# A change to a kernel

A Trainium2 kernel in Tile for eight cores. Each change is traced through the code before it is run; then its result is given, and at the end why.

## The reference

~~~python
import numpy as np
import jax
import jax.numpy as jnp
def _softmax(x, axis=-1):
    return jax.nn.softmax(x, axis=axis)
def _gelu(x):
    return jax.nn.gelu(x, approximate=True)
def _silu(x):
    return jax.nn.silu(x)
def _sigmoid(x):
    return jax.nn.sigmoid(x)
def _layernorm(x, axis=-1, eps=1e-05):
    m = jnp.mean(x, axis=axis, keepdims=True)
    v = jnp.var(x, axis=axis, keepdims=True)
    return (x - m) / jnp.sqrt(v + eps)
def _scatter_add(tgt, idx, src, axis=0):
    return tgt.at[idx].add(src)
def _segment_sum(src, seg, n):
    return jax.ops.segment_sum(src, seg, n)
kernel_name = 'mk_rec_standalone_d1_rec_r8_d2d4fa'
def setup_float32(seed: int=0):
    np.random.seed(seed)
    _w = jnp.asarray
    def _rec_inputs():
        import jax
        import jax.numpy as jnp
        _rk = jax.random.key(0)
        r_x = -0.000292821 + 1.00034 * jax.random.normal(jax.random.fold_in(_rk, 1), (512, 64, 64), jnp.float32)
        return r_x
    r_x = _rec_inputs()
    def _L0_rec_setup():
        import jax, jax.numpy as jnp
        import numpy as np
        B, F, D = (1024, 64, 64)
        key = jax.random.key(0)
        ks = jax.random.split(key, 7)
        return {'x': jax.random.normal(ks[0], (B, F, D), dtype=jnp.float32), 'W1': jax.random.normal(ks[1], (F, F * F), dtype=jnp.float32) * 0.02, 'b1': jax.random.normal(ks[2], (F,), dtype=jnp.float32) * 0.02, 'W2': jax.random.normal(ks[3], (F, F * F), dtype=jnp.float32) * 0.02, 'b2': jax.random.normal(ks[4], (F,), dtype=jnp.float32) * 0.02, 'Wfc': jax.random.normal(ks[5], (1, 2 * F), dtype=jnp.float32) * 0.02, 'bfc': jax.random.normal(ks[6], (1,), dtype=jnp.float32) * 0.02}
    _L0_rec_all = _L0_rec_setup()
    _L0_rec_in = {k: v for k, v in _L0_rec_all.items() if k in ('W1', 'b1', 'W2', 'b2', 'Wfc', 'bfc')}
    del _L0_rec_all
    return {'r_x': r_x, 'L0_rec_W1': _L0_rec_in['W1'], 'L0_rec_b1': _L0_rec_in['b1'], 'L0_rec_W2': _L0_rec_in['W2'], 'L0_rec_b2': _L0_rec_in['b2'], 'L0_rec_Wfc': _L0_rec_in['Wfc'], 'L0_rec_bfc': _L0_rec_in['bfc']}
def reference_float32(r_x, L0_rec_W1, L0_rec_b1, L0_rec_W2, L0_rec_b2, L0_rec_Wfc, L0_rec_bfc):
    import jax
    import jax.numpy as jnp
    def _L0_rec_ref(x, W1, b1, W2, b2, Wfc, bfc):
        import jax, jax.numpy as jnp
        import numpy as np
        B, F, D = (1024, 64, 64)
        b_, f0, d = x.shape
        x0 = x[:, :, None, :]
        h = x
        xs = []
        for W, b in ((W1, b1), (W2, b2)):
            z = (x0 * h[:, None, :, :]).reshape(b_, f0 * f0, d)
            h = jax.nn.relu(jnp.einsum('oc,bcd->bod', W, z) + b[None, :, None])
            xs.append(h)
        pooled = jnp.sum(jnp.concatenate(xs, axis=1), axis=2)
        return pooled @ Wfc.T + bfc
    y = _L0_rec_ref(r_x, L0_rec_W1, L0_rec_b1, L0_rec_W2, L0_rec_b2, L0_rec_Wfc, L0_rec_bfc)
    return y
_drawn_inputs = setup_float32
def setup_float32(seed=0):
    import zlib
    import numpy as np
    out = dict(_drawn_inputs(seed))
    spreads = {}
    factors = {'L0_rec_b2': 4.598}
    for name, (base, spread) in spreads.items():
        noise = np.random.default_rng([zlib.crc32(name.encode()), seed]).standard_normal(out[name].shape)
        drawn = base * np.exp(spread * noise) if base else spread * noise
        out[name] = jnp.asarray(drawn.astype(out[name].dtype))
    for name, factor in factors.items():
        out[name] = (out[name] * factor).astype(out[name].dtype)
    return out
def setup_inputs():
    return {k: jnp.asarray(v).astype(jnp.bfloat16) for k, v in setup_float32(0).items()}
def reference(**inputs):
    out = reference_float32(**{k: v.astype(jnp.float32) for k, v in inputs.items()})
    return jax.tree.map(lambda v: v.astype(jnp.bfloat16), out)
~~~

## The kernel

This version passes the check below.

~~~python
import contextlib
import ml_dtypes
import numpy as np
import concourse.bass as bass
import concourse.tile as tile
from concourse import mybir
BF = mybir.dt.bfloat16
F32 = mybir.dt.float32
AF = mybir.ActivationFunctionType
ALU = mybir.AluOpType
ET = mybir.EngineType
CHUNKS = [(0, 0, 128)] + [(k, 256 * k, 256) for k in range(1, 8)] + [(0, 128, 128)]
NCH = len(CHUNKS)
POOL_TILES = (2, 2, 2, 2)
BATCH_A = ((0, 1), (2, 3))
BATCH_C = ((0, 2), (1, 3))
BATCH_D = ((0, 3), (1, 2))
def input_shard_spec():
    return {"r_x": (("core_a", "core_b", "hbm"), None, None)}
def off_rows(c, cp, a2):
    return [(16 * c + 8 * a2 + r, 16 * cp + q) for q in range(16) for r in range(8)]
def within_rows(grp, part):
    o = 32 * grp
    if part == 0:
        return [(o + 16 * c + u, o + 16 * c + 8 + v) for c in range(2) for u in range(8) for v in range(8)]
    rows = [(o + 16 * c + 8 * h + u, o + 16 * c + 8 * h + 4 + v)
            for h in range(2) for c in range(2) for u in range(4) for v in range(4)]
    rows += [(o + 16 * c + 4 * m + u, o + 16 * c + 4 * m + 2 + v)
             for u in range(2) for c in range(2) for m in range(4) for v in range(2)]
    rows += [(o + 2 * m, o + 2 * m + 1) for m in range(16)]
    return rows + [None] * 16
def tiles():
    ts = [off_rows(*BATCH_A[g], a2) for g in range(2) for a2 in range(2)]
    ts += [within_rows(g, p) for g in range(2) for p in range(2)]
    ts += [off_rows(*BATCH_C[g], a2) for g in range(2) for a2 in range(2)]
    ts += [off_rows(*BATCH_D[g], a2) for g in range(2) for a2 in range(2)]
    return ts
def constants():
    ts = tiles()
    sel4 = np.zeros((4, 32, 4, 128), np.float32)
    sel2 = np.zeros((2, 64, 8, 128), np.float32)
    selt = np.zeros((128, 16, 64), np.float32)
    for t, rows in enumerate(ts):
        for m, pr in enumerate(rows):
            for i in pr or ():
                selt[m, t, i] = -1.0
                if t >= 8:
                    sel2[:, i, t - 8, m] = 1.0
                else:
                    grp, kind = (t // 2) % 2, 2 * (t // 4) + t % 2
                    sel4[grp::2, i - 32 * grp, kind, m] = 1.0
    bf = ml_dtypes.bfloat16
    ident = np.concatenate([np.eye(64), np.eye(64)], 0)
    return (sel4.reshape(128, 4, 128).astype(bf), sel2.reshape(128, 8, 128).astype(bf),
            selt.astype(bf), ident.astype(bf))
def kernel(tc, ins, outs):
    nc = tc.nc
    x, W1, b1, W2, b2, Wfc, bfc = (ins[k] for k in (
        "r_x", "L0_rec_W1", "L0_rec_b1", "L0_rec_W2", "L0_rec_b2", "L0_rec_Wfc", "L0_rec_bfc"))
    out = outs[0]
    sel4_d, sel2_d, selt_d, id_d = (
        nc.inline_tensor(v, name=n) for v, n in zip(constants(), ("sel4_c", "sel2_c", "selt_c", "id_c")))
    with contextlib.ExitStack() as es:
        cp = es.enter_context(tc.sbuf_pool(name="const", bufs=1))
        xp = es.enter_context(tc.sbuf_pool(name="xp", bufs=3))
        hp = es.enter_context(tc.sbuf_pool(name="hp", bufs=3))
        zp = es.enter_context(tc.sbuf_pool(name="zp", bufs=3))
        zsp = es.enter_context(tc.sbuf_pool(name="zsp", bufs=8))
        dp = es.enter_context(tc.tile_pool(name="dp", bufs=1, space=bass.MemoryType.DRAM))
        accp = es.enter_context(tc.psum_pool(name="accp", bufs=1))
        sqp = es.enter_context(tc.psum_pool(name="sqp", bufs=3))
        es.enter_context(tc.manual_schedule(engines={ET.PE, ET.Activation, ET.DVE, ET.Pool, ET.SP}))
        xs = cp.tile([128, 2048], BF, name="xs")
        xh = cp.tile([128, 2, 2, 2048], BF, name="xh")
        sel4 = cp.tile([128, 4, 128], BF, name="sel4")
        sel2 = cp.tile([128, 8, 128], BF, name="sel2")
        selt = cp.tile([128, 16, 64], BF, name="selt")
        ident = cp.tile([128, 64], BF, name="ident")
        wn = cp.tile([128, 4096], BF, name="wn")
        wp1 = cp.tile([64, 16, 128], BF, name="wp1")
        wdg = cp.tile([64, 64], BF, name="wdg")
        wp2 = cp.tile([128, 4096], BF, name="wp2")
        w1t = cp.tile([128, 16, 64], BF, name="w1t")
        w1d = cp.tile([128, 4, 64], BF, name="w1d")
        w2t = cp.tile([128, 32, 64], BF, name="w2t")
        wsq = cp.tile([128, 2, 2, 64], BF, name="wsq")
        bias = cp.tile([128, 2], BF, name="bias")
        wf = cp.tile([64, 2], BF, name="wf")
        wfp = cp.tile([64, 2, 15], BF, name="wfp")
        bfct = cp.tile([8, 1], BF, name="bfct")
        y = cp.tile([8, 8], F32, name="y")
        mine = cp.tile([8, 8], BF, name="mine")
        every = cp.tile([8, 8, 8], BF, name="every")
        hall = [cp.tile([64, 2, 2 * n], BF, name=f"hall{k}") for k, (_, _, n) in enumerate(CHUNKS)]
        scr = [dp.tile([8, 8, 2, n], BF, name=f"scr{k}") for k, (_, _, n) in enumerate(CHUNKS)]
        xv = x[:, :, :].rearrange("(g b) i d -> g i b d", g=2)
        def load_xs(eng, c0, n):
            for g in range(2):
                eng.dma_start(xs[64 * g:64 * g + 64, c0:c0 + n].rearrange("i (b d) -> i b d", d=64),
                              xv[g, :, c0 // 64:(c0 + n) // 64, :])
        def store_scr(k):
            _, c0, n = CHUNKS[k]
            for g in range(2):
                nc.sync.dma_start(scr[k][:, :, g, :].rearrange("r a n -> a r n"), xs[64 * g:64 * g + 64, c0:c0 + n])
        X = [None] * NCH
        H = [None] * NCH
        def load_x(k):
            n = CHUNKS[k][2]
            X[k] = xp.tile([128, 8, 2 * n], BF, name="X")
            src = scr[k][:, :, :, :].rearrange("r a g n -> r (a g n)").unsqueeze(0).to_broadcast([16, 8, 16 * n])
            nc.sync.dma_start(X[k][:].rearrange("p a n -> p (a n)"), src)
        def load_xh(eng, c0, n):
            for b in range(2):
                for g in range(2):
                    p0 = 64 * g + 16 * (b + 2)
                    eng.dma_start(xh[:, b, g, c0:c0 + n], xs[p0:p0 + 16, c0:c0 + n].unsqueeze(1).to_broadcast([16, 8, n]))
        load_xs(nc.sync, 0, 128)
        nc.sync.dma_start(wn[0:64, :], W1[:, :])
        load_xs(nc.sync, 256, 256)
        store_scr(0)
        nc.sync.dma_start(sel2[:], sel2_d[:, :, :])
        load_x(0)
        nc.sync.dma_start(wn[64:128, :], W2[:, :])
        store_scr(1)
        load_xs(nc.sync, 512, 1536)
        load_x(1)
        load_xs(nc.sync, 128, 128)
        nc.gpsimd.dma_start(sel4[:], sel4_d[:, :, :])
        nc.gpsimd.dma_start(ident[:], id_d[:, :])
        nc.gpsimd.dma_start(selt[:], selt_d[:, :, :])
        for g in range(2):
            nc.gpsimd.dma_start(bias[64 * g:64 * g + 64, 0:1], b1[:].unsqueeze(1))
        nc.vector.memset(wp1[:, 4:8, :], 0.0)
        nc.vector.memset(wsq[:], 0.0)
        nc.vector.memset(wfp[:], 0.0)
        def flat(base, dims):
            ap = wn[0:64, 0:1]
            return bass.AP(tensor=ap.tensor, offset=ap.offset + base, ap=[list(ap.ap[0])] + [[s, n] for s, n in dims])
        def padd(eng, t, lo, i0, j0, di, dj, shape):
            n = int(np.prod(shape))
            o_ = wp1[:, t:, :].rearrange("o t m -> o (t m)")[:, lo:lo + n]
            nm = "abc"[:len(shape)]
            o_ = o_.rearrange(f"o ({' '.join(nm)}) -> o {' '.join(nm)}", **dict(zip(nm, shape)))
            d1 = [(64 * i + j, s) for i, j, s in zip(di, dj, shape)]
            d2 = [(64 * j + i, s) for i, j, s in zip(di, dj, shape)]
            eng.tensor_tensor(o_, flat(64 * i0 + j0, d1), flat(64 * j0 + i0, d2), op=ALU.add)
        def sym_off(t0, pairs):
            for n_, (c, cp_) in enumerate(pairs):
                padd(nc.vector, t0 + 2 * n_, 0, 16 * c, 16 * cp_, (8, 0, 1), (0, 1, 0), (2, 16, 8))
        def sym_within(eng):
            for g in range(2):
                o = 32 * g
                padd(eng, 4 + 2 * g, 0, o, o + 8, (16, 1, 0), (16, 0, 1), (2, 8, 8))
                for h in range(2):
                    padd(eng, 5 + 2 * g, 32 * h, o + 8 * h, o + 8 * h + 4, (16, 1, 0), (16, 0, 1), (2, 4, 4))
                for u in range(2):
                    padd(eng, 5 + 2 * g, 64 + 16 * u, o + u, o + 2, (16, 4, 0), (16, 4, 1), (2, 4, 2))
                padd(eng, 5 + 2 * g, 96, o, o + 1, (2,), (2,), (16,))
        def prep_w1(half):
            ps = sqp.tile([128, 2, 512], F32, name="sq")
            psv = ps[:, 0, :].rearrange("p (t o) -> p t o", o=64)
            for t in range(8):
                nc.tensor.matmul(psv[:, t, :], lhsT=wp1[:, 8 * half + t, :], rhs=ident[0:64, :], start=True, stop=True)
            nc.vector.tensor_scalar(w1t[:, 8 * half:8 * half + 8, :], psv, 0.5, None, op0=ALU.mult)
            if half:
                nc.vector.tensor_copy(w1d[:], psv[:, 4:8, :])
        def prep_wsq():
            ps = sqp.tile([128, 2, 512], F32, name="sq")
            for g in range(2):
                for v, ts in enumerate((range(12), range(12, 16))):
                    cps = ps[64 * g:64 * g + 64, g, 64 * v:64 * v + 64]
                    for t in ts:
                        nc.tensor.matmul(cps, lhsT=selt[:, t, :], rhs=w1t[:, t, :], start=(t == ts[0]),
                                         stop=(v == 1 and t == ts[-1]))
                    if v == 0:
                        nc.tensor.matmul(cps, lhsT=wdg[:], rhs=ident[0:64, :], start=False, stop=True)
                nc.vector.tensor_copy(wsq[64 * g:64 * g + 64, :, g, :],
                                      ps[64 * g:64 * g + 64, g, 0:128].rearrange("p (v o) -> p v o", v=2))
        def prep_w2_perm(b):
            v2 = wn[64:128, :].rearrange("o (a r b q) -> o a b q r", r=8, a=8, q=16, b=4)
            nc.vector.tensor_copy(
                wp2[64:128, 1024 * b:1024 * b + 1024].rearrange("o (a q r) -> o a q r", a=8, q=16), v2[:, :, b])
        def prep_w2_t(h, eng):
            ps = sqp.tile([128, 2, 512], F32, name="sq")
            psv = ps[:].rearrange("p g n -> p (g n)").rearrange("p (t o) -> p t o", o=64)
            for t in range(16):
                tt = 16 * h + t
                nc.tensor.matmul(psv[:, t, :], lhsT=wp2[64:128, tt * 128:(tt + 1) * 128], rhs=ident[64:128, :],
                                 start=True, stop=True)
            eng(w2t[:, 16 * h:16 * h + 16, :], psv)
        acc1 = [None] * NCH
        acc2 = [None] * NCH
        PS, ZS, XQ, ZD, Z = {}, {}, {}, {}, {}
        def adds(k, bt):
            _, c0, n = CHUNKS[k]
            PS[k, bt] = [sqp.tile([128, 2, 512], F32, name="sq") for _ in range(2)]
            for t2 in range(2):
                if bt < 2:
                    for g in range(2):
                        for grp in range(2):
                            p0 = 64 * g + 32 * grp
                            nc.tensor.matmul(PS[k, bt][g][:, grp, t2 * n:(t2 + 1) * n],
                                             lhsT=sel4[p0:p0 + 32, 2 * bt + t2, :], rhs=xs[p0:p0 + 32, c0:c0 + n],
                                             start=True, stop=True, tile_position=(p0, 0))
                else:
                    for grp in range(2):
                        for g in range(2):
                            nc.tensor.matmul(PS[k, bt][g][:, grp, t2 * n:(t2 + 1) * n],
                                             lhsT=sel2[64 * g:64 * g + 64, 4 * (bt - 2) + 2 * grp + t2, :],
                                             rhs=xs[64 * g:64 * g + 64, c0:c0 + n], start=True, stop=True)
        def squares(k, bt):
            n = CHUNKS[k][2]
            ZS[k, bt] = [zsp.tile([128, 2, 2 * n], BF, name="zs") for _ in range(2)]
            for g in range(2):
                nc.scalar.activation(ZS[k, bt][g][:], PS[k, bt][g][:, :, 0:2 * n], AF.Square)
        def contr1(k, bt):
            n = CHUNKS[k][2]
            if bt == 0:
                acc1[k] = accp.tile([128, 512], F32, name="acc1")
            for grp in range(2):
                for t2 in range(2):
                    for g in range(2):
                        nc.tensor.matmul(acc1[k][64 * g:64 * g + 64, 0:n], lhsT=w1t[:, 4 * bt + 2 * grp + t2, :],
                                         rhs=ZS[k, bt][g][:, grp, t2 * n:(t2 + 1) * n],
                                         start=(bt == 0 and grp == 0 and t2 == 0), stop=False)
        def xsquare(k):
            _, c0, n = CHUNKS[k]
            XQ[k] = zsp.tile([128, n], BF, name="xq", bufs=3)
            nc.vector.tensor_tensor(XQ[k][:], xs[:, c0:c0 + n], xs[:, c0:c0 + n], op=ALU.mult)
        def contr_sq(k, both, stop):
            n = CHUNKS[k][2]
            vs = (0, 1) if both else (0,)
            for v in vs:
                for g in range(2):
                    nc.tensor.matmul(acc1[k][64 * g:64 * g + 64, 0:n], lhsT=wsq[:, v, g, :], rhs=XQ[k][:],
                                     start=False, stop=(stop and v == vs[-1]))
        def direct(k):
            _, c0, n = CHUNKS[k]
            ZD[k] = zsp.tile([128, 4, 2, n], BF, name="zdir", bufs=2)
            for grp, (c, cp_) in enumerate(BATCH_D):
                nc.vector.tensor_tensor(
                    ZD[k][:, 2 * grp:2 * grp + 2], X[k][:, 2 * c:2 * c + 2].rearrange("p a (g n) -> p a g n", g=2),
                    xh[:, cp_ - 2, :, c0:c0 + n].unsqueeze(1).to_broadcast([128, 2, 2, n]), op=ALU.mult)
        def contr_dir(k):
            n = CHUNKS[k][2]
            for t in range(4):
                for g in range(2):
                    nc.tensor.matmul(acc1[k][64 * g:64 * g + 64, 0:n], lhsT=w1d[:, t, :], rhs=ZD[k][:, t, g, :],
                                     start=False, stop=(t == 3))
        def evac(l, k):
            n = CHUNKS[k][2]
            acc = (acc1, acc2)[l][k]
            for g in range(2):
                nc.scalar.activation(hall[k][:, l, g * n:(g + 1) * n], acc[64 * g:64 * g + 64, 0:n], AF.Relu,
                                     bias=bias[64 * g:64 * g + 64, l:l + 1])
        def load_h(k):
            n = CHUNKS[k][2]
            H[k] = hp.tile([128, 4, 2 * n], BF, name="H")
            for b in range(4):
                nc.sync.dma_start(H[k][:, b, :], hall[k][16 * b:16 * b + 16, 0, :].unsqueeze(1).to_broadcast([16, 8, 2 * n]))
        def products(k, b):
            n = CHUNKS[k][2]
            npl = POOL_TILES[b]
            nd = 8 - npl
            zd = zp.tile([128, 8, 2 * n], BF, name="zd")
            zg = zp.tile([128, 2, 2 * n], BF, name="zg")
            Z[k, b] = (zd, zg)
            h = H[k][:, b, :].unsqueeze(1)
            nc.gpsimd.tensor_tensor(zg[:, 0:npl], X[k][:, nd:8], h.to_broadcast([128, npl, 2 * n]), op=ALU.mult)
            nc.vector.tensor_tensor(zd[:, 0:nd], X[k][:, 0:nd], h.to_broadcast([128, nd, 2 * n]), op=ALU.mult)
        def contr2(k, b):
            n = CHUNKS[k][2]
            nd = 8 - POOL_TILES[b]
            if b == 0:
                acc2[k] = accp.tile([128, 512], F32, name="acc2")
            for a in range(8):
                z = Z[k, b][0][:, a] if a < nd else Z[k, b][1][:, a - nd]
                for g in range(2):
                    nc.tensor.matmul(acc2[k][64 * g:64 * g + 64, 0:n], lhsT=w2t[:, b * 8 + a, :],
                                     rhs=z[:, g * n:(g + 1) * n], start=(b == 0 and a == 0), stop=(b == 3 and a == 7))
        def finish1(k):
            evac(0, k)
            load_h(k)
            if k + 2 < NCH:
                store_scr(k + 2)
                load_x(k + 2)
        sym_off(0, BATCH_A)
        sym_within(nc.gpsimd)
        sym_off(8, BATCH_C)
        sym_off(12, BATCH_D)
        nc.vector.tensor_copy(wdg[:], flat(0, [(65, 64)]))
        adds(0, 0)
        squares(0, 0)
        prep_w1(0)
        adds(0, 1)
        squares(0, 1)
        prep_w1(1)
        adds(0, 2)
        squares(0, 2)
        contr1(0, 0)
        contr1(0, 1)
        xsquare(0)
        adds(0, 3)
        squares(0, 3)
        prep_wsq()
        contr1(0, 2)
        contr1(0, 3)
        contr_sq(0, True, True)
        load_xh(nc.gpsimd, 256, 256)
        for g in range(2):
            nc.gpsimd.dma_start(bias[64 * g:64 * g + 64, 1:2], b2[:].unsqueeze(1))
        for l in range(2):
            nc.gpsimd.dma_start(wf[:, l:l + 1], Wfc[0, 64 * l:64 * l + 64].unsqueeze(1))
        nc.gpsimd.dma_start(bfct[:], bfc[:].unsqueeze(0).to_broadcast([8, 1]))
        finish1(0)
        load_xh(nc.sync, 512, 1536)
        load_xh(nc.sync, 128, 128)
        def l1_item(k, s):
            if s < 3:
                adds(k, s)
                squares(k, s)
                if s == 0:
                    xsquare(k)
            else:
                direct(k)
        def l1_contr(k, s):
            if s < 3:
                contr1(k, s)
                if s == 2:
                    contr_sq(k, False, False)
            else:
                contr_dir(k)
                finish1(k)
        for b in range(4):
            prep_w2_perm(b)
        l1_item(1, 0)
        prep_w2_t(0, nc.vector.tensor_copy)
        l1_item(1, 1)
        l1_contr(1, 0)
        prep_w2_t(1, nc.vector.tensor_copy)
        l1_item(1, 2)
        l1_contr(1, 1)
        l1_item(1, 3)
        l1_contr(1, 2)
        prev1, prev2 = (1, 3), None
        for l in range(2):
            nc.vector.tensor_copy(wfp[:, l, 7:8], wf[:, l:l + 1])
        for k in range(NCH):
            for b in range(4):
                if k + 2 < NCH:
                    l1_item(k + 2, b)
                if prev1:
                    l1_contr(*prev1)
                prev1 = (k + 2, b) if k + 2 < NCH else None
                products(k, b)
                if prev2:
                    contr2(*prev2)
                    if prev2[1] == 3:
                        evac(1, prev2[0])
                prev2 = (k, b)
        contr2(*prev2)
        evac(1, prev2[0])
        pl = sqp.tile([128, 2, 512], F32, name="sq")
        seq = [(0, k) for k in range(1, NCH)] + [(0, 0)] + [(1, k) for k in range(NCH)]
        for n_, (l, k) in enumerate(seq):
            row, c0, n = CHUNKS[k]
            o = pl[0:8, 0, :].rearrange("p (g n) -> p g n", g=2)[:, :, c0 % 256:c0 % 256 + n]
            nc.tensor.matmul(o, lhsT=wfp[:, l, 7 - row:15 - row],
                             rhs=hall[k][:, l, :].rearrange("p (g n) -> p g n", g=2),
                             start=(n_ == 0), stop=(n_ == len(seq) - 1))
        nc.vector.tensor_reduce(y[:], pl[0:8, 0, :].rearrange("p (b d) -> p b d", d=64), axis=mybir.AxisListType.X, op=ALU.add)
        nc.vector.tensor_scalar(mine[:], y[:], bfct[:], None, op0=ALU.add)
        with tc.collective(replica_groups=[list(range(8))], shared_outs=[every[:]], sems=1) as cc:
            (recv,) = cc.sems
            cc.remote_dma_broadcast_einops(every[:], mine[:], remote_sem=recv, repeat="R p f -> S p R f")
            cc.wait_inc(recv, 16, acquire=[every[:]])
        nc.sync.dma_start(out[:, 0].rearrange("(rg k b) -> k rg b", k=8, b=4), every[:].rearrange("k r (g b) -> k (r g) b", g=2))
~~~

## The check

Each version is built for the chip and then run in the instruction-level simulator with its race detector on. The run must end, and the outputs must be finite and agree with the reference within bounds. A version can fail by a data race, a semaphore race, a deadlock, NaN or inf, wrong values, a read of memory that it has not written, or a refusal by the build. The simulator fills memory that was never written with NaN and refuses most reads of bytes that still belong to an earlier tile. Tile gives a tile its slot at its first write; tiles of one tag take their slots in the order in which the code first writes them, while other ready work may be reordered; a deadlock over slots is found when the kernel is built.

## Change 1, to the kernel above

~~~diff
--- before.py
+++ after.py
@@ -9,8 +9,10 @@
 AF = mybir.ActivationFunctionType
 ALU = mybir.AluOpType
 ET = mybir.EngineType
-CHUNKS = [(0, 0, 128)] + [(k, 256 * k, 256) for k in range(1, 8)] + [(0, 128, 128)]
+CHUNKS = [(0, 0, 128), (0, 128, 128)] + [(k, 256 * k, 256) for k in range(1, 7)] + [(7, 1792, 128), (7, 1920, 128)]
 NCH = len(CHUNKS)
+C4 = 512
+DIRECT0 = 2
 POOL_TILES = (2, 2, 2, 2)
 BATCH_A = ((0, 1), (2, 3))
 BATCH_C = ((0, 2), (1, 3))
@@ -62,15 +64,16 @@
         nc.inline_tensor(v, name=n) for v, n in zip(constants(), ("sel4_c", "sel2_c", "selt_c", "id_c")))
     with contextlib.ExitStack() as es:
         cp = es.enter_context(tc.sbuf_pool(name="const", bufs=1))
-        xp = es.enter_context(tc.sbuf_pool(name="xp", bufs=3))
+        xp = es.enter_context(tc.sbuf_pool(name="xp", bufs=4))
         hp = es.enter_context(tc.sbuf_pool(name="hp", bufs=3))
-        zp = es.enter_context(tc.sbuf_pool(name="zp", bufs=3))
+        zp = es.enter_context(tc.sbuf_pool(name="zp", bufs=4))
         zsp = es.enter_context(tc.sbuf_pool(name="zsp", bufs=8))
         dp = es.enter_context(tc.tile_pool(name="dp", bufs=1, space=bass.MemoryType.DRAM))
         accp = es.enter_context(tc.psum_pool(name="accp", bufs=1))
         sqp = es.enter_context(tc.psum_pool(name="sqp", bufs=3))
         es.enter_context(tc.manual_schedule(engines={ET.PE, ET.Activation, ET.DVE, ET.Pool, ET.SP}))
         xs = cp.tile([128, 2048], BF, name="xs")
+        xs2 = cp.tile([128, 2048 - C4], BF, name="xs2")
         xh = cp.tile([128, 2, 2, 2048], BF, name="xh")
         sel4 = cp.tile([128, 4, 128], BF, name="sel4")
         sel2 = cp.tile([128, 8, 128], BF, name="sel2")
@@ -85,13 +88,16 @@
         w2t = cp.tile([128, 32, 64], BF, name="w2t")
         wsq = cp.tile([128, 2, 2, 64], BF, name="wsq")
         bias = cp.tile([128, 2], BF, name="bias")
-        wf = cp.tile([64, 2], BF, name="wf")
-        wfp = cp.tile([64, 2, 15], BF, name="wfp")
+        wf = cp.tile([64, 1], BF, name="wf")
+        wf2 = cp.tile([128, 1], BF, name="wf2")
+        wfp = cp.tile([64, 15], BF, name="wfp")
+        wfp2 = cp.tile([128, 2, 15], BF, name="wfp2")
         bfct = cp.tile([8, 1], BF, name="bfct")
         y = cp.tile([8, 8], F32, name="y")
         mine = cp.tile([8, 8], BF, name="mine")
         every = cp.tile([8, 8, 8], BF, name="every")
-        hall = [cp.tile([64, 2, 2 * n], BF, name=f"hall{k}") for k, (_, _, n) in enumerate(CHUNKS)]
+        h1 = [cp.tile([64, 2 * n], BF, name=f"h1_{k}") for k, (_, _, n) in enumerate(CHUNKS)]
+        h2 = [cp.tile([128, n], BF, name=f"h2_{k}") for k, (_, _, n) in enumerate(CHUNKS)]
         scr = [dp.tile([8, 8, 2, n], BF, name=f"scr{k}") for k, (_, _, n) in enumerate(CHUNKS)]
         xv = x[:, :, :].rearrange("(g b) i d -> g i b d", g=2)
         def load_xs(eng, c0, n):
@@ -114,25 +120,23 @@
                 for g in range(2):
                     p0 = 64 * g + 16 * (b + 2)
                     eng.dma_start(xh[:, b, g, c0:c0 + n], xs[p0:p0 + 16, c0:c0 + n].unsqueeze(1).to_broadcast([16, 8, n]))
+        nc.sync.dma_start(wn[0:64, :], W1[:, :])
         load_xs(nc.sync, 0, 128)
-        nc.sync.dma_start(wn[0:64, :], W1[:, :])
+        load_xs(nc.sync, 128, 128)
+        nc.sync.dma_start(wn[64:128, :], W2[:, :])
+        store_scr(0)
         load_xs(nc.sync, 256, 256)
-        store_scr(0)
-        nc.sync.dma_start(sel2[:], sel2_d[:, :, :])
         load_x(0)
-        nc.sync.dma_start(wn[64:128, :], W2[:, :])
-        store_scr(1)
-        load_xs(nc.sync, 512, 1536)
-        load_x(1)
-        load_xs(nc.sync, 128, 128)
         nc.gpsimd.dma_start(sel4[:], sel4_d[:, :, :])
         nc.gpsimd.dma_start(ident[:], id_d[:, :])
+        nc.gpsimd.dma_start(sel2[:], sel2_d[:, :, :])
         nc.gpsimd.dma_start(selt[:], selt_d[:, :, :])
         for g in range(2):
             nc.gpsimd.dma_start(bias[64 * g:64 * g + 64, 0:1], b1[:].unsqueeze(1))
         nc.vector.memset(wp1[:, 4:8, :], 0.0)
         nc.vector.memset(wsq[:], 0.0)
         nc.vector.memset(wfp[:], 0.0)
+        nc.vector.memset(wfp2[:], 0.0)
         def flat(base, dims):
             ap = wn[0:64, 0:1]
             return bass.AP(tensor=ap.tensor, offset=ap.offset + base, ap=[list(ap.ap[0])] + [[s, n] for s, n in dims])
@@ -144,50 +148,51 @@
             d1 = [(64 * i + j, s) for i, j, s in zip(di, dj, shape)]
             d2 = [(64 * j + i, s) for i, j, s in zip(di, dj, shape)]
             eng.tensor_tensor(o_, flat(64 * i0 + j0, d1), flat(64 * j0 + i0, d2), op=ALU.add)
-        def sym_off(t0, pairs):
+        def sym_off(eng, t0, pairs):
             for n_, (c, cp_) in enumerate(pairs):
-                padd(nc.vector, t0 + 2 * n_, 0, 16 * c, 16 * cp_, (8, 0, 1), (0, 1, 0), (2, 16, 8))
-        def sym_within(eng):
-            for g in range(2):
-                o = 32 * g
-                padd(eng, 4 + 2 * g, 0, o, o + 8, (16, 1, 0), (16, 0, 1), (2, 8, 8))
-                for h in range(2):
-                    padd(eng, 5 + 2 * g, 32 * h, o + 8 * h, o + 8 * h + 4, (16, 1, 0), (16, 0, 1), (2, 4, 4))
-                for u in range(2):
-                    padd(eng, 5 + 2 * g, 64 + 16 * u, o + u, o + 2, (16, 4, 0), (16, 4, 1), (2, 4, 2))
-                padd(eng, 5 + 2 * g, 96, o, o + 1, (2,), (2,), (16,))
+                padd(eng, t0 + 2 * n_, 0, 16 * c, 16 * cp_, (8, 0, 1), (0, 1, 0), (2, 16, 8))
+        def sym_within(eng, g):
+            o = 32 * g
+            padd(eng, 4 + 2 * g, 0, o, o + 8, (16, 1, 0), (16, 0, 1), (2, 8, 8))
+            for h in range(2):
+                padd(eng, 5 + 2 * g, 32 * h, o + 8 * h, o + 8 * h + 4, (16, 1, 0), (16, 0, 1), (2, 4, 4))
+            for u in range(2):
+                padd(eng, 5 + 2 * g, 64 + 16 * u, o + u, o + 2, (16, 4, 0), (16, 4, 1), (2, 4, 2))
+            padd(eng, 5 + 2 * g, 96, o, o + 1, (2,), (2,), (16,))
+        def prep_tile():
+            return accp.tile([128, 512], F32, name="acc2")
         def prep_w1(half):
-            ps = sqp.tile([128, 2, 512], F32, name="sq")
-            psv = ps[:, 0, :].rearrange("p (t o) -> p t o", o=64)
+            ps = prep_tile()
+            psv = ps[:].rearrange("p (t o) -> p t o", o=64)
             for t in range(8):
                 nc.tensor.matmul(psv[:, t, :], lhsT=wp1[:, 8 * half + t, :], rhs=ident[0:64, :], start=True, stop=True)
             nc.vector.tensor_scalar(w1t[:, 8 * half:8 * half + 8, :], psv, 0.5, None, op0=ALU.mult)
             if half:
                 nc.vector.tensor_copy(w1d[:], psv[:, 4:8, :])
         def prep_wsq():
-            ps = sqp.tile([128, 2, 512], F32, name="sq")
+            ps = prep_tile()
+            for v, nt in enumerate((12, 16)):
+                for g in range(2):
+                    cps = ps[64 * g:64 * g + 64, 128 * v + 64 * g:128 * v + 64 * g + 64]
+                    nc.tensor.matmul(cps, lhsT=wdg[:], rhs=ident[0:64, :], start=True, stop=False)
+                    for t in range(nt):
+                        nc.tensor.matmul(cps, lhsT=selt[:, t, :], rhs=w1t[:, t, :], start=False, stop=(t == nt - 1))
             for g in range(2):
-                for v, ts in enumerate((range(12), range(12, 16))):
-                    cps = ps[64 * g:64 * g + 64, g, 64 * v:64 * v + 64]
-                    for t in ts:
-                        nc.tensor.matmul(cps, lhsT=selt[:, t, :], rhs=w1t[:, t, :], start=(t == ts[0]),
-                                         stop=(v == 1 and t == ts[-1]))
-                    if v == 0:
-                        nc.tensor.matmul(cps, lhsT=wdg[:], rhs=ident[0:64, :], start=False, stop=True)
-                nc.vector.tensor_copy(wsq[64 * g:64 * g + 64, :, g, :],
-                                      ps[64 * g:64 * g + 64, g, 0:128].rearrange("p (v o) -> p v o", v=2))
-        def prep_w2_perm(b):
+                nc.vector.tensor_copy(
+                    wsq[64 * g:64 * g + 64, :, g, :],
+                    ps[64 * g:64 * g + 64, 0:256].rearrange("p (v g o) -> p v g o", v=2, g=2)[:, :, g, :])
+        def prep_w2_perm(eng, b):
             v2 = wn[64:128, :].rearrange("o (a r b q) -> o a b q r", r=8, a=8, q=16, b=4)
-            nc.vector.tensor_copy(
+            eng.tensor_copy(
                 wp2[64:128, 1024 * b:1024 * b + 1024].rearrange("o (a q r) -> o a q r", a=8, q=16), v2[:, :, b])
-        def prep_w2_t(h, eng):
-            ps = sqp.tile([128, 2, 512], F32, name="sq")
-            psv = ps[:].rearrange("p g n -> p (g n)").rearrange("p (t o) -> p t o", o=64)
-            for t in range(16):
-                tt = 16 * h + t
-                nc.tensor.matmul(psv[:, t, :], lhsT=wp2[64:128, tt * 128:(tt + 1) * 128], rhs=ident[64:128, :],
+        def prep_w2_t(b):
+            ps = prep_tile()
+            psv = ps[:].rearrange("p (t o) -> p t o", o=64)
+            for a in range(8):
+                tt = 8 * b + a
+                nc.tensor.matmul(psv[:, a, :], lhsT=wp2[64:128, tt * 128:(tt + 1) * 128], rhs=ident[64:128, :],
                                  start=True, stop=True)
-            eng(w2t[:, 16 * h:16 * h + 16, :], psv)
+            nc.vector.tensor_copy(w2t[:, 8 * b:8 * b + 8, :], psv)
         acc1 = [None] * NCH
         acc2 = [None] * NCH
         PS, ZS, XQ, ZD, Z = {}, {}, {}, {}, {}
@@ -195,12 +200,13 @@
             _, c0, n = CHUNKS[k]
             PS[k, bt] = [sqp.tile([128, 2, 512], F32, name="sq") for _ in range(2)]
             for t2 in range(2):
-                if bt < 2:
+                if bt < 2 or (bt == 2 and c0 >= C4):
+                    src = xs[:, c0:c0 + n] if bt < 2 else xs2[:, c0 - C4:c0 - C4 + n]
                     for g in range(2):
                         for grp in range(2):
                             p0 = 64 * g + 32 * grp
                             nc.tensor.matmul(PS[k, bt][g][:, grp, t2 * n:(t2 + 1) * n],
-                                             lhsT=sel4[p0:p0 + 32, 2 * bt + t2, :], rhs=xs[p0:p0 + 32, c0:c0 + n],
+                                             lhsT=sel4[p0:p0 + 32, 2 * (bt % 2) + t2, :], rhs=src[p0:p0 + 32, :],
                                              start=True, stop=True, tile_position=(p0, 0))
                 else:
                     for grp in range(2):
@@ -222,18 +228,18 @@
                     for g in range(2):
                         nc.tensor.matmul(acc1[k][64 * g:64 * g + 64, 0:n], lhsT=w1t[:, 4 * bt + 2 * grp + t2, :],
                                          rhs=ZS[k, bt][g][:, grp, t2 * n:(t2 + 1) * n],
-                                         start=(bt == 0 and grp == 0 and t2 == 0), stop=False)
+                                         start=(bt == 0 and grp == 0 and t2 == 0),
+                                         stop=(bt == 3 and grp == 1 and t2 == 1))
         def xsquare(k):
             _, c0, n = CHUNKS[k]
             XQ[k] = zsp.tile([128, n], BF, name="xq", bufs=3)
             nc.vector.tensor_tensor(XQ[k][:], xs[:, c0:c0 + n], xs[:, c0:c0 + n], op=ALU.mult)
-        def contr_sq(k, both, stop):
-            n = CHUNKS[k][2]
-            vs = (0, 1) if both else (0,)
-            for v in vs:
-                for g in range(2):
-                    nc.tensor.matmul(acc1[k][64 * g:64 * g + 64, 0:n], lhsT=wsq[:, v, g, :], rhs=XQ[k][:],
-                                     start=False, stop=(stop and v == vs[-1]))
+        def contr_sq(k):
+            n = CHUNKS[k][2]
+            v = 0 if k >= DIRECT0 else 1
+            for g in range(2):
+                nc.tensor.matmul(acc1[k][64 * g:64 * g + 64, 0:n], lhsT=wsq[:, v, g, :], rhs=XQ[k][:],
+                                 start=False, stop=False)
         def direct(k):
             _, c0, n = CHUNKS[k]
             ZD[k] = zsp.tile([128, 4, 2, n], BF, name="zdir", bufs=2)
@@ -249,15 +255,17 @@
                                      start=False, stop=(t == 3))
         def evac(l, k):
             n = CHUNKS[k][2]
-            acc = (acc1, acc2)[l][k]
-            for g in range(2):
-                nc.scalar.activation(hall[k][:, l, g * n:(g + 1) * n], acc[64 * g:64 * g + 64, 0:n], AF.Relu,
-                                     bias=bias[64 * g:64 * g + 64, l:l + 1])
+            if l == 0:
+                for g in range(2):
+                    nc.scalar.activation(h1[k][:, g * n:(g + 1) * n], acc1[k][64 * g:64 * g + 64, 0:n], AF.Relu,
+                                         bias=bias[64 * g:64 * g + 64, 0:1])
+            else:
+                nc.scalar.activation(h2[k][:], acc2[k][:, 0:n], AF.Relu, bias=bias[:, 1:2])
         def load_h(k):
             n = CHUNKS[k][2]
             H[k] = hp.tile([128, 4, 2 * n], BF, name="H")
             for b in range(4):
-                nc.sync.dma_start(H[k][:, b, :], hall[k][16 * b:16 * b + 16, 0, :].unsqueeze(1).to_broadcast([16, 8, 2 * n]))
+                nc.sync.dma_start(H[k][:, b, :], h1[k][16 * b:16 * b + 16, :].unsqueeze(1).to_broadcast([16, 8, 2 * n]))
         def products(k, b):
             n = CHUNKS[k][2]
             npl = POOL_TILES[b]
@@ -281,42 +289,12 @@
         def finish1(k):
             evac(0, k)
             load_h(k)
+            if k + 1 < NCH:
+                load_x(k + 1)
             if k + 2 < NCH:
                 store_scr(k + 2)
-                load_x(k + 2)
-        sym_off(0, BATCH_A)
-        sym_within(nc.gpsimd)
-        sym_off(8, BATCH_C)
-        sym_off(12, BATCH_D)
-        nc.vector.tensor_copy(wdg[:], flat(0, [(65, 64)]))
-        adds(0, 0)
-        squares(0, 0)
-        prep_w1(0)
-        adds(0, 1)
-        squares(0, 1)
-        prep_w1(1)
-        adds(0, 2)
-        squares(0, 2)
-        contr1(0, 0)
-        contr1(0, 1)
-        xsquare(0)
-        adds(0, 3)
-        squares(0, 3)
-        prep_wsq()
-        contr1(0, 2)
-        contr1(0, 3)
-        contr_sq(0, True, True)
-        load_xh(nc.gpsimd, 256, 256)
-        for g in range(2):
-            nc.gpsimd.dma_start(bias[64 * g:64 * g + 64, 1:2], b2[:].unsqueeze(1))
-        for l in range(2):
-            nc.gpsimd.dma_start(wf[:, l:l + 1], Wfc[0, 64 * l:64 * l + 64].unsqueeze(1))
-        nc.gpsimd.dma_start(bfct[:], bfc[:].unsqueeze(0).to_broadcast([8, 1]))
-        finish1(0)
-        load_xh(nc.sync, 512, 1536)
-        load_xh(nc.sync, 128, 128)
         def l1_item(k, s):
-            if s < 3:
+            if s < 3 or k < DIRECT0:
                 adds(k, s)
                 squares(k, s)
                 if s == 0:
@@ -324,27 +302,65 @@
             else:
                 direct(k)
         def l1_contr(k, s):
-            if s < 3:
+            if s < 3 or k < DIRECT0:
+                if s == 3:
+                    contr_sq(k)
                 contr1(k, s)
-                if s == 2:
-                    contr_sq(k, False, False)
             else:
+                contr_sq(k)
                 contr_dir(k)
+            if s == 3:
                 finish1(k)
-        for b in range(4):
-            prep_w2_perm(b)
+        POOLED = {}
+        def pool_rows(l, k, first=False, last=False):
+            if first:
+                POOLED[0] = sqp.tile([128, 2, 512], F32, name="sq")
+            row, c0, n = CHUNKS[k]
+            o = POOLED[0][0:8, 0, :].rearrange("p (g n) -> p g n", g=2)[:, :, c0 % 256:c0 % 256 + n]
+            if l == 0:
+                nc.tensor.matmul(o, lhsT=wfp[:, 7 - row:15 - row], rhs=h1[k][:].rearrange("p (g n) -> p g n", g=2),
+                                 start=first, stop=last)
+            else:
+                for g in range(2):
+                    nc.tensor.matmul(o[:, g, :], lhsT=wfp2[:, g, 7 - row:15 - row], rhs=h2[k][:],
+                                     start=first, stop=last and g == 1)
+        sym_off(nc.vector, 0, BATCH_A)
+        sym_within(nc.gpsimd, 0)
+        sym_within(nc.vector, 1)
+        sym_off(nc.gpsimd, 12, BATCH_D)
+        sym_off(nc.vector, 8, BATCH_C)
+        nc.vector.tensor_copy(wdg[:], flat(0, [(65, 64)]))
+        for b in (1, 3):
+            prep_w2_perm(nc.gpsimd, b)
+        l1_item(0, 0)
+        l1_item(0, 1)
+        l1_item(0, 2)
+        prep_w1(0)
+        l1_item(0, 3)
+        prep_w1(1)
+        l1_contr(0, 0)
+        l1_contr(0, 1)
+        prep_wsq()
+        store_scr(1)
         l1_item(1, 0)
-        prep_w2_t(0, nc.vector.tensor_copy)
-        l1_item(1, 1)
-        l1_contr(1, 0)
-        prep_w2_t(1, nc.vector.tensor_copy)
-        l1_item(1, 2)
-        l1_contr(1, 1)
-        l1_item(1, 3)
-        l1_contr(1, 2)
+        l1_contr(0, 2)
+        l1_contr(0, 3)
+        for g in range(2):
+            nc.gpsimd.dma_start(bias[64 * g:64 * g + 64, 1:2], b2[:].unsqueeze(1))
+            nc.gpsimd.dma_start(wf2[64 * g:64 * g + 64, :], Wfc[0, 64:128].unsqueeze(1))
+        nc.gpsimd.dma_start(wf[:], Wfc[0, 0:64].unsqueeze(1))
+        nc.gpsimd.dma_start(bfct[:], bfc[:].unsqueeze(0).to_broadcast([8, 1]))
+        for b in (0, 2):
+            prep_w2_perm(nc.vector, b)
+        for s in range(1, 4):
+            prep_w2_t(s - 1)
+            l1_item(1, s)
+            l1_contr(1, s - 1)
+            if s == 1:
+                load_xh(nc.sync, 256, 256)
+                load_xs(nc.sync, 512, 1536)
+        prep_w2_t(3)
         prev1, prev2 = (1, 3), None
-        for l in range(2):
-            nc.vector.tensor_copy(wfp[:, l, 7:8], wf[:, l:l + 1])
         for k in range(NCH):
             for b in range(4):
                 if k + 2 < NCH:
@@ -353,21 +369,34 @@
                     l1_contr(*prev1)
                 prev1 = (k + 2, b) if k + 2 < NCH else None
                 products(k, b)
+                if k == 0 and b == 1:
+                    for g in range(2):
+                        for n_, c in enumerate((0, 2, 1, 3)):
+                            p0 = 64 * g + 16 * n_
+                            nc.sync.dma_start(xs2[p0:p0 + 16, :].rearrange("i (b d) -> i b d", d=64),
+                                              xv[g, 16 * c:16 * c + 16, C4 // 64:32, :])
+                if k == 0 and b == 3:
+                    load_xh(nc.sync, 512, 1536)
+                    nc.vector.tensor_copy(wfp[:, 7:8], wf[:])
+                    for g in range(2):
+                        nc.vector.tensor_copy(wfp2[64 * g:64 * g + 64, g, 7:8], wf2[64 * g:64 * g + 64, :])
                 if prev2:
                     contr2(*prev2)
                     if prev2[1] == 3:
                         evac(1, prev2[0])
+                if k == NCH - 2:
+                    for n_ in range(3 * b, min(3 * b + 3, NCH)):
+                        pool_rows(0, (n_ + 2) % NCH, first=(n_ == 0))
+                if k == NCH - 1:
+                    for n_ in range(3 * b, min(3 * b + 3, NCH - 2)):
+                        pool_rows(1, n_)
+                    if b == 2:
+                        pool_rows(1, NCH - 2)
                 prev2 = (k, b)
         contr2(*prev2)
         evac(1, prev2[0])
-        pl = sqp.tile([128, 2, 512], F32, name="sq")
-        seq = [(0, k) for k in range(1, NCH)] + [(0, 0)] + [(1, k) for k in range(NCH)]
-        for n_, (l, k) in enumerate(seq):
-            row, c0, n = CHUNKS[k]
-            o = pl[0:8, 0, :].rearrange("p (g n) -> p g n", g=2)[:, :, c0 % 256:c0 % 256 + n]
-            nc.tensor.matmul(o, lhsT=wfp[:, l, 7 - row:15 - row],
-                             rhs=hall[k][:, l, :].rearrange("p (g n) -> p g n", g=2),
-                             start=(n_ == 0), stop=(n_ == len(seq) - 1))
+        pool_rows(1, NCH - 1, last=True)
+        pl = POOLED[0]
         nc.vector.tensor_reduce(y[:], pl[0:8, 0, :].rearrange("p (b d) -> p b d", d=64), axis=mybir.AxisListType.X, op=ALU.add)
         nc.vector.tensor_scalar(mine[:], y[:], bfct[:], None, op0=ALU.add)
         with tc.collective(replica_groups=[list(range(8))], shared_outs=[every[:]], sems=1) as cc:
~~~

### Trace

1. Hunks in order.
   - CHUNKS becomes ten entries (two of 128, six of 256, two of 128), with `C4 = 512` and `DIRECT0 = 2`.
   - xp and zp go from 3 to 4 bufs, and `xs2` [128,1536] is new.
   - wf/wfp are split into wf, wf2, wfp, wfp2, and hall into h1 [64,2n] and h2 [128,n].
   - The input DMAs are reordered.
   - Symmetrisation and the W2 permutation are shared between DVE and Pool.
   - The prep tiles move from tag "sq" to tag "acc2".
   - prep_wsq now sums v=1 over all 16 tiles.
   - adds with bt=2 uses xs2 for c0 ≥ 512.
   - contr_sq uses one v, and the stop flags move.
   - finish1 loads X[k+1] and stores scr k+2.
   - The prologue is rewritten.
   - The pooling matmuls move into the last two trips.

2. Chunks. Starts are 0, 128, 256, 512, ..., 1536, 1792, 1920, and rows are 0,0,1..6,7,7. `c0 % 256` gives 0,128,0,...,0,0,128, so every (row, column) of the pooled [8,2,256] is covered once. This agrees with the old mapping to `out`.

3. xs2 meaning. Is sel4 kind `2 * (bt % 2) + t2` right for bt=2? The loads put x blocks (0,2,1,3) at rows 0, 16, 32, 48 of each g. Kinds 0 and 1 pair row 8*a2+r with row 16+q in each 32-row group, from BATCH_A. In xs2 that is x block 0 with 2 for grp 0 and 1 with 3 for grp 1, which is BATCH_C. Row order is the same `off_rows`, so w1t tiles 8..11 match. Each (g, grp) row tile writes its own bank of `PS[k, bt][g][:, grp]`, so two row tiles do not share a bank.

4. xs2 timing. First use is chunk 3 (c0=512): `l1_item(3, 2)` at k=1, b=2. The load is written at k=0, b=1, on SP, and fills all 1536 columns. The slice for chunk 9 is 1920-512=1408 to 1536, inside the tile. The source [16,24,64] equals the destination shape.

5. Square correction. For k<2, all four bt batches run as squares, so the correction must cover 16 tiles: v=1, `range(16)`, plus wdg once. For k≥2, v=0 covers 12 tiles and `contr_dir` adds batch D with w1d, unhalved. Both equal the reference. For acc1, start is at bt=0. The stop comes at contr1(k,3) for k<2, where contr_sq is issued before it, and at contr_dir t=3 otherwise.

6. PSUM bits in prep_wsq. Does `start=True` for v=1 destroy v=0? A starting matmul clears bits over the bank and the quadrants written, not data, per the Trainium skill's PSUM page. Group v=0 on the same quadrants is already finished, and g=0 and g=1 sit in different quadrants. Data of v=0 survives. The copy reads columns 128v+64g on partitions 64g: exactly those written. Four groups of [64,64] fit one 512-column bank.

7. Slots of tag "acc2" (one). First writes come in order prep_w1(0), prep_w1(1), prep_wsq, prep_w2_t(0..3), acc2[0]. Could one need something behind its successor? prep_w1's DVE copies need only the matmuls. w1t feeds prep_wsq, and its copies follow on DVE. prep_w2_t(0) and (2) use the DVE permutations written before the loop; (1) and (3) use Pool permutations issued ahead of the bias DMAs. No reader waits on a later tile. acc2[k] is evacuated after contr2(k,3), before contr2(k+1,0) writes. PSUM totals 2 + 3×2 = 8 banks.

8. Tag "zs" (eight). The prologue issues l1_item(0,0..3), which is 8 tiles, before any contr1. The ninth is first written in squares(1,0), after l1_contr(0,0) and (0,1) in PE order, which free four. The adds tiles need ACT squares only. The "sq" tag (three) rotates on those squares. No cycle. "xq": contr_sq(k) trails xsquare(k+1) at most, within 3.

9. acc1 (one slot). acc1[0] is evacuated in finish1(0), reached by l1_contr(0,3), before contr1(1,0). acc1[1] ends at k=0, b=0 and acc1[2] starts at b=1.

10. X, scr and H. store_scr(0), load_x(0) and store_scr(1) are in the prologue. finish1(0) loads X[1] and stores 2; finish1(1), at k=0 b=0, loads X[2] and stores 3. xs columns 512 on were loaded at s=1, earlier. Middle: finish1(5) at k=4 loads X[6] from scr6, stored by finish1(4). Last: finish1(8) loads X[9]; finish1(9) loads nothing. direct(k+2) at trip k, b=3 follows X[k+2] from b=0. X[4] reuses X[0] after products(0,3). On SP, load_h(0) waits for evac(0,0), which needs nothing behind it on SP.

11. xh. direct(2) reads columns 256..511, loaded at s=1. direct(3), at k=1 b=3, reads 512 on, loaded at k=0 b=3. Chunks 0 and 1 never call direct, so xh 0..255 is left unread.

12. h2 and bias. evac(1) reads `bias[:, 1:2]` on 128 partitions, and both halves are DMAed from b2. h2[k] is fully written by one activation.

13. Pooling. At k=8 the trips cover l=0 chunks 2,3,4 / 5,6,7 / 8,9,0 / 1. h1[9] comes from finish1(9) at k=8 b=0. The first matmul, chunk 2, has n=256 and covers all 512 columns with start. At k=9, h2 chunks 0..2, 3..5, 6..8 follow, and evac(1,8) occurs at k=9 b=0. Chunk 9 closes the group. wfp2 has nonzero weights only at partitions 64g for plane g, so g halves do not mix. wf, wf2 and both memsets precede the copies at k=0 b=3. The POOLED slot is taken after the last adds (chunk 9, at k=7), so holding it starves nobody.

14. Engine legality. Pool gets `tensor_copy` and adds wholly in SBUF, with three free dims as before; none touches PSUM. Pool's consecutive ops read wn, not each other's output. DVE inputs of each op share a start partition. Wp1 tiles: 0–3 DVE, 4–5 Pool, 6–7 DVE, 8–11 DVE, 12–15 Pool: all written.

15. Space. Roughly 32 (X), 40 (zd, zg), 26 (zsp), 12 (H) and about 70 KiB of constants come to about 180 KiB, below 208.

16. Weighing. No fault was found. The riskiest new access is the adds(3,2) read of xs2, closed by the SP loads at `if k == 0 and b == 1`. Next is the prep use of "acc2", closed by its DVE copies coming before every following tile. The forecast is a pass.

Verdict before the run: it passes the check (chance of passing: 87 in 100).

### Result

The version passed the check.

## Why change 1 passed

A near version produced NaN or inf:

~~~text
concourse.bass_interp.WorkerFailure: Worker process crashed during simulation: 1 (exit code 1), 2 (exit code 1), 3 (exit code 1), 4 (exit code 1), 5 (exit code 1), 6 (exit code 1), 7 (exit code 1), 8 (exit code 1)
Worker 1 raised bass_rust.NonfiniteError: scr1_164 has 262144 nan elements, 100%
(The other workers' errors are in this exception's `raised`, and on stderr.)
~~~

From that version to this one:

~~~diff
--- before.py
+++ after.py
@@ -342,4 +342,5 @@
         l1_contr(0, 1)
         prep_wsq()
+        store_scr(1)
         l1_item(1, 0)
         l1_contr(0, 2)
@@ -350,5 +351,4 @@
         nc.gpsimd.dma_start(wf[:], Wfc[0, 0:64].unsqueeze(1))
         nc.gpsimd.dma_start(bfct[:], bfc[:].unsqueeze(0).to_broadcast([8, 1]))
-        store_scr(1)
         for b in (0, 2):
             prep_w2_perm(nc.vector, b)
@@ -359,4 +359,5 @@
             if s == 1:
                 load_xh(nc.sync, 256, 256)
+                load_xs(nc.sync, 512, 1536)
         prep_w2_t(3)
         prev1, prev2 = (1, 3), None
@@ -369,6 +370,4 @@
                 prev1 = (k + 2, b) if k + 2 < NCH else None
                 products(k, b)
-                if k == 0 and b == 0:
-                    load_xs(nc.sync, 512, 1536)
                 if k == 0 and b == 1:
                     for g in range(2):
~~~

The easiest place to break is chunk 1's round trip through DRAM. `finish1(0)`, reached by `l1_contr(0, 3)`, calls `load_x(k + 1)`, which reads `scr[1]`; the only writer is `store_scr(1)`. Dependencies follow code order, so a read written ahead of the store has nothing to wait for. In this version `store_scr(1)` follows `prep_wsq()`, ahead of `l1_contr(0, 3)`.

The near version put it after the `bfct` DMA, behind that call. Its message fits: `scr1_164 has 262144 nan elements, 100%`. `scr[1]` holds 8·8·2·128 = 16384 elements and `load_x` broadcasts them 16 times, giving 262144. Nothing else in the code reads `scr[1]`, so the load was this one. The rule that unwritten memory holds NaN comes from the stated check.

The other two hunks guard a similar order. The near version called `load_xs(nc.sync, 512, 1536)` after `products(0, 0)`. By then the same trip had run `l1_contr(1, 3)`, whose `finish1(1)` calls `store_scr(3)` and reads xs from column 512. That second fault was not run, as the first stopped it. Here the load stands at `s == 1`, before the k loop.

The trace in hindsight. Step 10 decided it: it follows X loads to their stores and says "xs columns 512 on were loaded at s=1, earlier", which is the second order the near version broke. For chunk 1 it says only that `store_scr(1)` is "in the prologue". `l1_contr(0, 3)` is in the prologue too, so the deciding order, store before `finish1(0)`, was left unstated. Step 16 named xs2 as riskiest instead. The result settles the slot doubts of steps 7 to 9, when the kernel is built, and, in the simulator, the write order of xs2 and POOLED; it settles nothing about the chip.

To carry over. When a staging store and its load are split between a prologue and a helper such as `finish1`, list for each chunk the store and the first load in code order, and check the first trips separately from the steady loop.
